# A change to a kernel

A Trainium2 kernel in raw Bass. Each change is traced through the code before it is run; then its result is given, and at the end why.

## The inputs

From the reference program:

~~~python
kernel_name = 'mk_hybrid_d1_jaxref_r4_8c7cec'
~~~

The reference program's inputs, by name, type and shape:

~~~text
L0_attn_a_x: float32 [4, 1024, 256]
L0_attn_a_Wd_q_w: float32 [256, 128]
L0_attn_a_Wd_q_b: float32 [128]
L0_attn_a_Wu_q_w: float32 [128, 256]
L0_attn_a_Wu_q_b: float32 [256]
L0_attn_a_Wq_r_w: float32 [128, 256]
L0_attn_a_Wq_r_b: float32 [256]
L0_attn_a_Wk_r_w: float32 [256, 256]
L0_attn_a_Wk_r_b: float32 [256]
L0_attn_a_Wd_kv_w: float32 [256, 128]
L0_attn_a_Wd_kv_b: float32 [128]
L0_attn_a_Wu_k_w: float32 [128, 256]
L0_attn_a_Wu_k_b: float32 [256]
L0_attn_a_Wu_v_w: float32 [128, 256]
L0_attn_a_Wu_v_b: float32 [256]
L0_attn_a_Wo_w: float32 [256, 256]
L0_attn_a_Wo_b: float32 [256]
L0_attn_b_W_x: float32 [256, 256]
L0_attn_b_W_z: float32 [256, 256]
L0_attn_b_W_params: float32 [96, 256]
L0_attn_b_conv_w: float32 [256, 1, 4]
L0_attn_b_W_dt: float32 [256, 64]
L0_attn_b_b_dt: float32 [256]
L0_attn_b_A_log: float32 [256, 16]
L0_attn_b_D_param: float32 [256]
L0_attn_b_W_out: float32 [256, 256]
L0_ffn_W_fc: float32 [1024, 256]
L0_ffn_W_proj: float32 [256, 1024]
~~~

## The kernel

This version passes the check below. Parts that the changes do not touch are left out, as marked.

~~~python
import numpy as np
from contextlib import ExitStack
import concourse.bass as bass
from concourse import mybir
F32 = mybir.dt.float32
BF16 = mybir.dt.bfloat16
I32 = mybir.dt.int32
ALU = mybir.AluOpType
ACT = mybir.ActivationFunctionType
AX_X = mybir.AxisListType.X
P = 128
B, S, D = 4, 1024, 256
# ... lines 13 to 15 left out
TPB = S // TW
# ... lines 17 to 20 left out
G = 4
NG = H // G
QT = S // P
# ... lines 24 to 27 left out
NS = 16
# ... lines 29 to 40 left out
            found[-1][2] += 1
        else:
            found.append([row, part, 1])
    return found
Q_RUNS, K_RUNS = runs_of(Q_PARTS), runs_of(K_PARTS)
STACK_LOAD = 16 * (len(K_RUNS) + 2 * len(Q_RUNS))
LIF_STEPS, BETA, THRESHOLD = 5, 0.9, 1.0
def spike_thresholds():
    f = np.float32
    def spikes(y):
        mem, count = f(0), 0
        for _ in range(LIF_STEPS):
            reset = f(mem - f(THRESHOLD) > 0)
            mem = f(f(f(f(BETA) * mem) + y) - f(reset * f(THRESHOLD)))
            count += int(mem - f(THRESHOLD) > 0)
        return count
    found = []
    for k in range(1, LIF_STEPS + 1):
        low, high = (int(np.array(v, f).view(np.int32)) for v in (0.0, 64.0))
        while high - low > 1:
            mid = (low + high) // 2
            if spikes(np.array(mid, np.int32).view(f)[()]) >= k:
                high = mid
            else:
                low = mid
        found.append(float(np.array(low, np.int32).view(f)))
    return found
THETA = spike_thresholds()
def by_itself(eng, waited):
    eng.sem_inc(waited, 1)
class Mem:
    def __init__(self, nc, ctx):
        self.nc, self.ctx = nc, ctx
        self.numbers = []
    def sb(self, name, shape, dt=F32, side=None):
        return self.ctx.enter_context(self.nc.sbuf_tensor(name, shape, dt, side=side))
    def bank(self, name):
        return self.ctx.enter_context(self.nc.psum_tensor(name, [P, TW], F32))
    def sem(self, name):
        sem = self.ctx.enter_context(self.nc.semaphore(name))
        self.numbers.append(sem.num)
        return sem
# ... lines 83 to 93 stand in the diff
    with ExitStack() as ctx:
        m = Mem(nc, ctx)
        ident, row_max, neg_max, neg_rest, neg_parts = (
            begun[n] for n in ("ident", "row_max", "neg_max", "neg_rest", "neg_parts"))
        norm = TokenNorm(m, x, ident, "_p")
        cosT = m.sb("cosT", [P, S])
        sinT = m.sb("sinT", [P, S])
        wdq = m.sb("wdq", [P, DC, LAT])
        wdkv = m.sb("wdkv", [P, DC, LAT])
        wq = m.sb("wq", [P, 2, D])
        wkc = m.sb("wkc", [P, D])
        wkr = m.sb("wkr", [P, DC, D])
        wv = m.sb("wv", [P, D])
        bv, bo, wo = m.sb("bv", [P, DC]), m.sb("bo", [P, D]), m.sb("wo_p", [P, DC, D])
        bv_wide = m.sb("bv_wide", [P, DC, P])
        bcol = m.sb("bcol", [P, 2 + 4 * SIDES])
        xn = m.sb("xn", [P, 2, DC, TW])
        ct = m.sb("ct", [P, 2, TW])
        rot = m.sb("rot", [P, SIDES, 4, TW])
        full = m.sb("full", [P, CHUNKS, TW])
        rest = m.sb("rest", [P, CHUNKS, TW])
        parts = m.sb("parts", [P, CHUNKS, 3, TW], BF16)
        tr_bank = [m.bank(f"tr_bank{c}") for c in range(DC)]
        bias_bank, lat_bank = m.bank("bias_bank"), m.bank("lat_bank")
        comp_banks, rot_banks = (ctx.enter_context(nc.psum_tensor(n, [P, DC, TW], F32)) for n in ("comp_banks", "rot_banks"))
        comp_bank, rot_bank = ([banks[:, c] for c in range(DC)] for banks in (comp_banks, rot_banks))
        ident_in, consts_in = m.sem("ident_in"), m.sem("consts_in")
        x_in = [m.sem("x_in0"), m.sem("x_in1")]
        bias_in, wide, bias_made, bias_kept = m.sem("bias_in"), m.sem("wide"), m.sem("bias_made"), m.sem("bias_kept")
        proj_ready, latent_kept, rotated = m.sem("proj_ready"), m.sem("latent_kept"), m.sem("rotated")
        summed, high_kept, mid_kept = m.sem("summed"), m.sem("high_kept"), m.sem("mid_kept")
        rest_ready, low_kept, v_kept = m.sem("rest_ready"), m.sem("low_kept"), m.sem("v_kept")
        stack_in, neg_in = m.sem("first_stack_in"), m.sem("first_neg_in")
        unit_ready, unit_max, top_ready, turned, neg_ready, neg_split, ones_set = (
            m.sem(n) for n in ("unit_ready", "unit_max", "top_ready", "first_turned", "first_neg", "first_split", "first_ones"))
        parts_out = [m.sem(f"parts_out{u}") for u in range(CHUNKS)]
        loads = [(wkr[:], io["Wk_r"].rearrange("(c p) n -> p c n", p=P)),
                 (wdkv[:], io["Wd_kv"].rearrange("(c p) n -> p c n", p=P)),
                 (wdq[:], io["Wd_q"].rearrange("(c p) n -> p c n", p=P)),
                 (bcol[:], io["bcol_attn"]), (cosT[:], io["cos"]), (sinT[:], io["sin"]),
                 (wq[:, 0, :], io["Wu_q"]), (wq[:, 1, :], io["Wq_r"]),
                 (wkc[:], io["Wu_k"]), (wv[:], io["Wu_v"])]
        bias_loads = [(bv[:], io["bv"]), (bo[:], io["bo"].partition_broadcast(P)),
                      (wo[:], io["Wo"].rearrange("(c p) n -> p c n", p=P))]
        CONSTS = 16 * len(loads)
        x_dram = io["x"].rearrange("b (i j p) d -> (b i) p j d", j=TW // P, p=P)
        KV, ROT_K, Q, V, COMP_K, ROT_Q, COMP_Q = 0, 1, 3, 4, 6, 8, 10
        UNITS = 12
# ... lines 142 to 147 stand in the diff
            return (1 - side) * DC
        @block.sync
        def _(sp):
            def load_x(t):
                if t >= 2:
                    sp.wait_ge(norm.scaled, BLOCKS * (t - 1))
                sp.dma_start(x[:, BLOCKS * t:BLOCKS * t + BLOCKS], x_dram[t]).then_inc(x_in[t % 2], 16)
            load_x(0)
            sp.dma_start(ident[:], io["ident"]).then_inc(ident_in, 16)
            for dst, src in loads[:4]:
                sp.dma_start(dst, src).then_inc(consts_in, 16)
            load_x(1)
            for dst, src in loads[4:]:
                sp.dma_start(dst, src).then_inc(consts_in, 16)
            load_x(2)
            for dst, src in bias_loads:
                sp.dma_start(dst, src).then_inc(bias_in, 16)
            for t in range(NT):
                b, half = t // TPB, t % TPB
                if t + 3 < NT:
                    load_x(t + 3)
                if t == TPB + 1:
                    for u in range(CHUNKS):
                        sp.wait_ge(parts_out[u], OUT * TPB)
                    for g in range(2):
                        load_stack(sp, split_scr, begun[f"qs{g}"], begun[f"ks{g}"], g, stack_in)
                for u in range(CHUNKS):
                    sp.wait_ge(low_kept, t * CHUNKS + u + 1)
                    side, c = 1 - u // DC, u % DC
                    for n in range(NG):
                        sp.dma_start(split_scr[(side * B + b) * NG + n, :, c * (HD // 2):(c + 1) * (HD // 2), :,
                                               half * TW:(half + 1) * TW].rearrange("s i j t -> (i j) s t"),
                                     parts[n * (P // NG):(n + 1) * (P // NG), u]).then_inc(parts_out[u], 16)
            sp.wait_ge(neg_split, 4)
            for part in range(3):
                sp.dma_start(begun["qs0"][SROWS + part:SROWS + part + 1, 0], neg_parts[:, 0, part, :]).then_inc(neg_in, 16)
            sp.wait_ge(stack_in, 2 * STACK_LOAD)
            sp.wait_ge(bias_in, 48)
            for u in range(CHUNKS):
                sp.wait_ge(parts_out[u], OUT * NT)
            sp.wait_ge(neg_in, 48)
        @block.gpsimd
        def _(pool):
            norm.start_pool(nc)
            pool.wait_ge(norm.set, 1)
            for g in range(2):
                nc.gpsimd.memset(begun[f"ks{g}"][SROWS:MROWS], 1.0).then_inc(ones_set, 1)
                pool.wait_ge(ones_set, g + 1)
# ... lines 196 to 211 left out
            nc.gpsimd.tensor_copy(neg_parts[:, 0, 0], neg_max[:, 0]).then_inc(neg_split, 1)
            pool.wait_ge(neg_split, 1)
            nc.gpsimd.tensor_tensor(neg_rest[:, 0], neg_max[:, 0], neg_parts[:, 0, 0], ALU.subtract).then_inc(neg_split, 1)
# ... lines 215 to 220 left out
        def _(pe):
# ... lines 222 to 226 left out
            def latent(t, u):
                if u == 0:
                    pe.wait_ge(latent_kept, t * 2 + 1)
                elif t:
# ... lines 231 to 236 left out
                    cols = slice(c * P, (c + 1) * P)
                    if side == 1:
                        if t:
                            pe.wait_ge(rotated, (t - 1) * SIDES * ROTS + ROTS + 2 * c + 2)
                        for k in range(DC):
                            mm = nc.tensor.matmul(rot_bank[c], wkr[:, k, cols], xn[:, t % 2, k],
                                                  start=(k == 0), stop=(k == DC - 1))
                    else:
                        pe.wait_ge(latent_kept, t * 2 + 2)
                        pe.wait_ge(rotated, t * SIDES * ROTS + 2 * c + 2)
                        mm = nc.tensor.matmul(rot_bank[c], wq[:, 1, cols], ct[:, 0], start=True, stop=True)
                    mm.then_inc(proj_ready, 1)
            def compact(t, side):
                for c in range(DC):
                    cols = slice(c * P, (c + 1) * P)
                    if side == 0 or t:
                        pe.wait_ge(summed, t * CHUNKS + (1 - side) * DC - DC + c + 1)
                    mm = nc.tensor.matmul(comp_bank[c], wkc[:, cols] if side == 1 else wq[:, 0, cols], ct[:, side],
                                          start=True, stop=True)
                    mm.then_inc(proj_ready, 1)
            def values(t):
                pe.wait_ge(latent_kept, t * 2 + 1)
                pe.wait_ge(norm.kept, t * DC + DC)
                for pair in range(2):
                    for j in range(2):
                        tok = slice((2 * pair + j) * P, (2 * pair + j + 1) * P)
                        mm = nc.tensor.matmul(tr_bank[pair][:, j * D:(j + 1) * D], ct[:, 1, tok], wv[:], start=True, stop=True)
                    mm.then_inc(proj_ready, 1)
            turn(0)
            pe.wait_ge(consts_in, CONSTS)
            for t in range(NT):
                pe.wait_ge(norm.kept, t * DC + DC)
                latent(t, 1)
                rotary(t, 1)
                latent(t, 0)
                values(t)
                compact(t, 1)
                if t + 1 < NT:
                    turn(t + 1)
                rotary(t, 0)
                compact(t, 0)
            pe.wait_ge(wide, 1)
            for c in range(DC):
# ... lines 280 to 286 stand in the diff
                elif n == 1:
                    pe.wait_ge(summed, NT * CHUNKS)
                else:
                    pe.wait_ge(unit_max, n - 1)
                for kh in range(2):
                    mm = nc.tensor.matmul(max_banks[n % 2][:, kh], begun["qs0"][0:SROWS, half, j, qt * P:(qt + 1) * P],
                                          begun["ks0"][0:SROWS, j, kh * TW:(kh + 1) * TW], start=True, stop=True)
                mm.then_inc(unit_ready, 1)
                if n == PAIRS // 2 + 2:
                    pe.wait_ge(v_kept, NT * 2)
                    pe.wait_ge(top_ready, 1)
                    nc.tensor.transpose(tr_bank[0][0:PAIRS // 2, 0:P], row_max[:, 0], ident[:]).then_inc(turned, 1)
        @block.scalar
        def _(act):
            nc.scalar.preload_act_table_set("natural_log_exp_and_others")
            def keep_xn(t):
                norm.keep(nc, act, t, tr_bank, lambda c: xn[:, t % 2, c])
            def keep_v(t):
                b, half = t // TPB, t % TPB
                for pair in range(2):
                    act.wait_ge(proj_ready, t * UNITS + V + pair + 1)
                    j = half * 4 + 2 * pair
                    nc.scalar.activation(vT[:, b * NG:(b + 1) * NG, j:j + 2, :].rearrange("p g j n -> p j g n"),
                                         tr_bank[pair][:].rearrange("p (j g n) -> p j g n", j=2, g=NG), ACT.Copy)\
                        .then_inc(v_kept, 1)
            def keep_latent(t, u):
                act.wait_ge(proj_ready, t * UNITS + (Q if u == 0 else KV) + 1)
                nc.scalar.activation(ct[:, u], lat_bank[:], ACT.Identity, bias=bcol[:, u:u + 1])\
                    .then_inc(latent_kept, 1)
            def high(t, side):
                for u in (parts_of(side), parts_of(side) + 1):
                    act.wait_ge(summed, t * CHUNKS + u + 1)
                    act.wait_ge(parts_out[u], OUT * t)
                    nc.scalar.activation(parts[:, u, 0], full[:, u], ACT.Copy).then_inc(high_kept, 1)
            def middle(t, side):
                for u in (parts_of(side), parts_of(side) + 1):
                    act.wait_ge(rest_ready, t * CHUNKS + u + 1)
                    nc.scalar.activation(parts[:, u, 1], rest[:, u], ACT.Copy).then_inc(mid_kept, 1)
            norm.guess(nc, act, 0)
            norm.scale(nc, act, 0, 0)
            norm.guess(nc, act, 1)
            keep_xn(0)
# ... lines 329 to 349 left out
        def _(dve):
# ... lines 351 to 353 left out
            def rotate(t, side):
                half = t % TPB
                bias = bcol[:, 2 + 4 * side:4 + 4 * side]
                cos, sin = (table[:, half * TW:(half + 1) * TW] for table in (cosT, sinT))
                r = rot[:, 1 - side]
                if t:
                    dve.wait_ge(summed, (t - 1) * CHUNKS + parts_of(side) + DC)
                for c, tables in enumerate(((cos, sin), (sin, cos))):
                    dve.wait_ge(proj_ready, t * UNITS + (ROT_K if side == 1 else ROT_Q) + c + 1)
                    for i, table in enumerate(tables):
                        nc.vector.scalar_tensor_tensor(r[:, 2 * c + i], rot_bank[c], bias[:, c:c + 1], table,
                                                       ALU.add, ALU.mult).then_inc(rotated, 1)
            def join(t, side):
                n = t * SIDES * ROTS + (1 - side) * ROTS
                bias = bcol[:, 4 + 4 * side:6 + 4 * side]
                r = rot[:, 1 - side]
                for c in range(DC):
                    dve.wait_ge(proj_ready, t * UNITS + (COMP_K if side == 1 else COMP_Q) + c + 1)
                    dve.wait_ge(rotated, n + (1 if c == 0 else 4))
                    nc.vector.scalar_tensor_tensor(comp_bank[c], comp_bank[c], bias[:, c:c + 1], r[:, 3 * c],
                                                   ALU.add, ALU.add).then_inc(rotated, 1)
                for c in range(DC):
                    u = parts_of(side) + c
                    dve.wait_ge(rotated, n + 5 + c)
                    if t:
                        dve.wait_ge(rest_ready, (t - 1) * CHUNKS + u + 1)
                        dve.wait_ge(high_kept, (t - 1) * CHUNKS + u + 1)
                    nc.vector.tensor_tensor(full[:, u], comp_bank[c], r[:, 2 - c], ALU.subtract if c == 0 else ALU.add)\
                        .then_inc(summed, 1)
            for t in range(2):
                statistics(t)
                norm.finish(nc, dve, t)
            dve.wait_ge(consts_in, CONSTS)
            for t in range(NT):
                rotate(t, 1)
                if t + 2 < NT:
                    statistics(t + 2)
                join(t, 1)
                if t + 2 < NT:
                    norm.finish(nc, dve, t + 2)
                rotate(t, 0)
                join(t, 0)
                if t == 0:
                    dve.wait_ge(bias_in, 48)
                    for c in range(DC):
                        ins = nc.vector.tensor_copy(bv_wide[:, c], bv[:, c:c + 1].to_broadcast([P, P]))
# ... lines 400 to 410 stand in the diff
                if n == PAIRS // 2 + 3:
# ... lines 412 to 418 stand in the diff
    for row, part, n in K_RUNS:
        eng.dma_start(k[row * HD:(row + n) * HD], k_in[part * HD:(part + n) * HD]).then_inc(done, 16)
    for row, part, n in Q_RUNS:
        for h in range(2):
            eng.dma_start(q[row * HD:(row + n) * HD, h], q_in[part * HD:(part + n) * HD, :, h * TW:(h + 1) * TW])\
                .then_inc(done, 16)
LOADED = 3
def early_heads(m):
    return {n: m.sb(n, shape, dt, side="right") for n, shape, dt in (
        ("recip_heads", [3 * H, B, S], BF16), ("o_in", [P, LOADED, DC, TW], F32), ("wo", [P, DC, D], F32),
        ("head_rows", [3 * H, D], F32), ("head_parts", [3 * H, D], BF16))}
def load_heads(sp, by_rows, o_in, t, done):
    b, half = t // TPB, t % TPB
    for c in range(DC):
        sp.dma_start(o_in[:, t % LOADED, c, :],
                     by_rows[b * H + c * (H // DC):b * H + (c + 1) * (H // DC), 0:HD, half * TW:(half + 1) * TW])\
            .then_inc(done, 16)
def split_recips(nc, dve, sums, parts, done):
    nc.vector.reciprocal(sums[:], sums[:]).then_inc(done, 1)
    dve.wait_ge(done, 1)
    nc.vector.tensor_copy(parts[:, 0], sums[:]).then_inc(done, 1)
    dve.wait_ge(done, 2)
    nc.vector.tensor_tensor(sums[:], sums[:], parts[:, 0], ALU.subtract).then_inc(done, 1)
    dve.wait_ge(done, 3)
    nc.vector.tensor_copy(parts[:, 1], sums[:]).then_inc(done, 1)
    dve.wait_ge(done, 4)
    nc.vector.tensor_tensor(parts[:, 2], sums[:], parts[:, 1], ALU.subtract).then_inc(done, 1)
def attend(nc, io, x, vT, split_scr, begun, o_scr, recip_scr, early, done_with):
    NGT = B * NG
    UNITS = G * QT * 2
# ... lines 449 to 462 stand in the diff
        EARLY = (B - 1) * H
        sums = m.sb("early_sums", [2 * EARLY, TW])
        recip_parts = m.sb("early_parts", [2 * EARLY, 3, TW], BF16)
        max_bank = [m.bank(f"max_bank{i}") for i in range(MB)]
        score_bank = [m.ctx.enter_context(nc.psum_tensor(f"score_bank{i}", [P, 2, TW], F32)) for i in range(2)]
        o_bank = m.bank("o_bank")
        ones_set, v_set = m.sem("ones_set"), m.sem("v_set")
        stack_in = [m.sem(f"stack_in{i}") for i in range(3)]
        max_ready, reduced, row_max_ready = m.sem("max_ready"), m.sem("reduced"), m.sem("row_max_ready")
        turned, neg_ready, neg_split = m.sem("turned"), m.sem("neg_ready"), m.sem("neg_split")
        max_rows_in = [m.sem(f"max_rows_in{i}") for i in range(2)]
        scores_ready, probs_ready, pv_done = m.sem("scores_ready"), m.sem("probs_ready"), m.sem("pv_done")
        o_kept = m.sem("o_kept")
        o_out = [m.sem(f"o_out{i}") for i in range(2)]
        sums_in, recip_split, recips_out, recips_in, early_in = (
            m.sem(n) for n in ("early_sums_in", "early_split", "early_out", "early_back", "early_heads"))
        by_rows = o_scr.rearrange("g (j r) t -> (g j) r t", r=2 * HD)
        pool_waited = m.sem("pool_waited_attend")
        recip_heads, o_in, head_rows, head_parts = (early[n] for n in ("recip_heads", "o_in", "head_rows", "head_parts"))
# ... lines 482 to 488 stand in the diff
                    body(it * 3 + r, r, it, True)
            body(NGT - 1, (NGT - 1) % 3, (NGT - 1) // 3, False)
        @block.sync
        def _(sp):
            sp.sem_clear(done_with)
            for h in range(2):
                sp.sem_inc(max_rows_in[h], 64 if h == 0 else 16)
                sp.sem_inc(o_out[h], 16)
            def load(g, r):
                load_stack(sp, split_scr, qs[r], ks[r], g, stack_in[r])
            def max_rows(g, r, h):
                sp.wait_ge(neg_split, g * 8 + 4 * h + 12)
                for part in range(3):
                    sp.dma_start(qs[r][SROWS + part:SROWS + part + 1, h], neg_parts[:, h, part, :]).then_inc(max_rows_in[h], 16)
            def o_to_dram(g, h):
                sp.wait_ge(o_kept, g * 2 + h + 3)
                sp.dma_start(o_scr[bass.ds(g, 1), :, h * TW:(h + 1) * TW].rearrange("a p t -> (a p) t"), o_sb[:, h])\
                    .then_inc(o_out[h], 16)
            def early_batches():
                for h in range(2):
                    sp.wait_ge(o_out[h], 16 * (NGT - 1) + 16)
                sp.dma_start(sums[:], by_rows[0:EARLY, HD, :].rearrange("g (h t) -> g h t", t=TW)).then_inc(sums_in, 16)
                for t in range(LOADED):
                    load_heads(sp, by_rows, o_in, t, early_in)
                for part in range(3):
                    sp.dma_start(head_rows[part * H:(part + 1) * H], io["head_of"]).then_inc(head_in, 16)
                sp.dma_start(early["wo"][:], io["Wo"].rearrange("(c p) n -> p c n", p=P)).then_inc(head_in, 16)
                sp.wait_ge(recip_split, 5)
                sp.dma_start(recip_scr[:, 0:EARLY].rearrange("s g (h t) -> (g h) s t", t=TW), recip_parts[:])\
                    .then_inc(recips_out, 16)
                sp.wait_ge(recips_out, 16)
                for part in range(3):
                    sp.dma_start(recip_heads[part * H:(part + 1) * H, 0:B - 1],
                                 recip_scr[part, 0:EARLY].rearrange("(b h) t -> h b t", h=H)).then_inc(recips_in, 16)
            def body(g, r, with_next=True, with_load=True):
                max_rows(g, r, 1)
                if with_load:
                    sp.wait_ge(scores_ready, g * 2 * STEPS + 1)
                    load(g + 2, (r + 2) % 3)
                if with_next:
                    max_rows(g + 1, (r + 1) % 3, 0)
                else:
# ... lines 531 to 533 left out
            for g in range(2):
                sp.sem_inc(stack_in[g], STACK_LOAD)
# ... lines 536 to 546 left out
        def _(pool):
            pool.sem_inc(neg_split, 12)
            nc.gpsimd.memset(vg[0][:, :, :, HD:], 1.0).then_inc(ones_set, 1)
            pool.wait_ge(ones_set, 1)
            def v_of(g, r):
                pool.wait_ge(pv_done, g * STEPS + STEPS)
                by_itself(pool, pool_waited)
                nc.gpsimd.tensor_copy(vg[r][:, :, :, 0:HD], vT[:, bass.ds(g, 1), :, :]
                                      .rearrange("p a k (j i) -> p (a k) j i", i=HD)).then_inc(v_set, 1)
            def split(g, h):
                n = g * 8 + 4 * h + 8
                pool.wait_ge(neg_ready, g * 2 + h + 1)
                pool.wait_ge(max_rows_in[h], g * 48 + 16)
                by_itself(pool, pool_waited)
                nc.gpsimd.tensor_copy(neg_parts[:, h, 0], neg_max[:, h]).then_inc(neg_split, 1)
                pool.wait_ge(neg_split, n + 1)
                nc.gpsimd.tensor_tensor(neg_rest[:, h], neg_max[:, h], neg_parts[:, h, 0], ALU.subtract)\
                    .then_inc(neg_split, 1)
                pool.wait_ge(neg_split, n + 2)
                by_itself(pool, pool_waited)
                nc.gpsimd.tensor_copy(neg_parts[:, h, 1], neg_rest[:, h]).then_inc(neg_split, 1)
                pool.wait_ge(neg_split, n + 3)
                nc.gpsimd.tensor_tensor(neg_parts[:, h, 2], neg_rest[:, h], neg_parts[:, h, 1], ALU.subtract)\
                    .then_inc(neg_split, 1)
            def add_biases(g):
                part = x[:, bass.ds(g * (T // P // NGT), T // P // NGT)]
                nc.gpsimd.tensor_tensor(part, part, begun["b_row"][:].unsqueeze(1).to_broadcast([P, T // P // NGT, D]), ALU.add)\
                    .then_inc(biased, 1)
            def body(g, r, it, with_next):
                split(g, 1)
                if with_next:
                    v_of(g + 1, (r + 1) % 3)
                    split(g + 1, 0)
                add_biases(g)
            v_of(0, 0)
            pool.wait_ge(v_set, 1)
            for i in (1, 2):
                nc.gpsimd.memset(vg[i][:, :, :, HD:], 1.0).then_inc(ones_set, 1)
                pool.wait_ge(ones_set, i + 1)
            nc.gpsimd.memset(ks[2][SROWS:MROWS], 1.0).then_inc(ones_set, 1)
            pool.wait_ge(ones_set, 4)
            groups(pool, body)
            pool.wait_ge(head_in, 16 * 4)
            nc.gpsimd.tensor_copy(head_parts[:], head_rows[:]).then_inc(head_set, 1)
        @block.tensor
# ... lines 592 to 598 stand in the diff
                pe.wait_ge(reduced, g * UNITS + a + 1)
                nc.tensor.matmul(max_bank[(r + a) % MB][:], qs[r][0:SROWS, half, j, qt * P:(qt + 1) * P],
                                 ks[r][0:SROWS, j, kh * TW:(kh + 1) * TW], start=True, stop=True)\
                    .then_inc(max_ready, 1)
            def turn(g, h, bank):
                pe.wait_ge(row_max_ready, g * 2 + h + 1)
                nc.tensor.transpose(bank[0:HU // 2, 0:P], row_max[:, h], ident[:]).then_inc(turned, 1)
            def scores(g, r, s, pair):
                pe.wait_ge(probs_ready, g * 2 * STEPS + 2 * s + pair + 1)
                qh, kt = s // QT, s % QT
                for j in (2 * pair, 2 * pair + 1):
                    mm = nc.tensor.matmul(score_bank[pair][:, j % 2], ks[r][0:MROWS, j, kt * P:(kt + 1) * P],
                                          qs[r][0:MROWS, qh, j, :], start=True, stop=True)
                mm.then_inc(scores_ready, 1)
            def body(g, r, it, with_next):
                for s in range(STEPS):
                    if s % QT == 0:
# ... lines 616 to 641 stand in the diff
                qh, kt = s // QT, s % QT
                if s == 0:
                    pe.wait_ge(v_set, g + 1)
                    pe.wait_ge(ones_set, 3)
                if kt == 0:
                    pe.wait_ge(o_kept, g * 2 + qh + 2)
                pe.wait_ge(probs_ready, g * 2 * STEPS + 2 * s + 4)
                for j in range(G):
# ... lines 650 to 656 stand in the diff
            act.sem_inc(probs_ready, 2)
            def body(g, r, it, with_next):
                for s in range(STEPS):
                    act.wait_ge(pv_done, g * STEPS + (3 * STEPS + s - 1))
                    for pair in range(2):
                        act.wait_ge(scores_ready, g * 2 * STEPS + 2 * s + pair + 2)
                        nc.scalar.activation(probs[:, s % 2, 2 * pair:2 * pair + 2], score_bank[pair][:], ACT.Exp,
                                             scale=SOFTMAX_SCALE).then_inc(probs_ready, 1)
# ... lines 665 to 672 stand in the diff
                dve.wait_ge(max_ready, g * UNITS + a + 1)
                nc.vector.tensor_reduce(mx[:, a // HU, a % HU:a % HU + 1], max_bank[(r + a) % MB][:], AX_X, ALU.max)\
                    .then_inc(reduced, 1)
            def both_halves(g, h):
                dve.wait_ge(reduced, g * UNITS + (h + 1) * HU + MB)
                nc.vector.tensor_reduce(row_max[:, h], mx[:, h].rearrange("p (u k) -> p u k", k=2), AX_X, ALU.max)\
                    .then_inc(row_max_ready, 1)
            def negate(g, h, bank):
                dve.wait_ge(turned, g * 2 + h + 1)
                dve.wait_ge(neg_split, g * 8 + 4 * h + 4)
                nc.vector.tensor_scalar(neg_max[:, h], bank[0:HU // 2, 0:P], -1.0, None, ALU.mult)\
                    .then_inc(neg_ready, 1)
            def keep_o(g, qh):
                dve.wait_ge(pv_done, g * STEPS + (3 * STEPS + (qh + 1) * QT))
                dve.wait_ge(o_out[qh], g * 16 + 16)
                nc.vector.tensor_copy(o_sb[:, qh], o_bank[:]).then_inc(o_kept, 1)
            def body(g, r, it, with_next):
                for s in range(STEPS):
                    for i in range(4):
                        if i == 3 and s == TURN_NOW:
                            negate(g, 1, turn_bank(r, s))
                        if i == 3 and s == TURN_NEXT and with_next:
                            negate(g + 1, 0, turn_bank(r, s))
                        if i == 3 and s == 0 and r > 0:
# ... lines 697 to 711 stand in the diff
class TokenNorm:
    def __init__(self, m, x, ident, tag, scaled_x=None):
        self.x, self.ident = x, ident
        self.stats, self.moments = m.sb("stats" + tag, [P, BLOCKS, 6]), m.sb("moments" + tag, [P, BLOCKS, 2])
        self.log_var, self.guess_rs, self.step, self.rs, self.neg_mean = (
            m.sb(n + tag, [P, BLOCKS]) for n in ("log_var", "guess_rs", "step", "rs", "neg_mean"))
        self.eps_col = m.sb("eps_col" + tag, [P, 1])
        self.scaled_x = m.sb("scaled_x" + tag, [P, BLOCKS, D]) if scaled_x is None else scaled_x
        self.set, self.counted, self.moments_made, self.guessed, self.stepped, self.factors, self.scaled, self.turned, self.kept = (
            m.sem(n + tag) for n in ("norm_set", "counted", "moments_made", "guessed", "stepped", "factors", "scaled",
                                     "turned", "kept"))
    def start_pool(self, nc):
        nc.gpsimd.memset(self.eps_col[:], EPS).then_inc(self.set, 1)
    def statistics(self, nc, dve, k, t):
        if k:
            dve.wait_ge(self.guessed, 2 * k)
        for b in range(BLOCKS):
            nc.vector.bn_stats(self.stats[:, b], self.x[:, BLOCKS * t + b]).then_inc(self.counted, 1)
        for b in range(BLOCKS):
            dve.wait_ge(self.counted, BLOCKS * k + b + 1)
            nc.vector.bn_aggr(self.moments[:, b], self.stats[:, b]).then_inc(self.moments_made, 1)
    def guess(self, nc, act, k):
        if k:
            act.wait_ge(self.factors, k)
        else:
            act.wait_ge(self.set, 1)
        act.wait_ge(self.moments_made, BLOCKS * k + BLOCKS)
        nc.scalar.activation(self.log_var[:], self.moments[:, :, 1], ACT.Ln, bias=self.eps_col[:]).then_inc(self.guessed, 1)
        act.wait_ge(self.guessed, 2 * k + 1)
        nc.scalar.activation(self.guess_rs[:], self.log_var[:], ACT.Exp, scale=-0.5).then_inc(self.guessed, 1)
    def finish(self, nc, dve, k):
        dve.wait_ge(self.guessed, 2 * k + 2)
        nc.vector.scalar_tensor_tensor(self.step[:], self.moments[:, :, 1], EPS, self.guess_rs[:], ALU.add, ALU.mult)\
            .then_inc(self.stepped, 1)
        dve.wait_ge(self.stepped, 3 * k + 1)
        nc.vector.scalar_tensor_tensor(self.step[:], self.step[:], -0.5, self.guess_rs[:], ALU.mult, ALU.mult)\
            .then_inc(self.stepped, 1)
        dve.wait_ge(self.stepped, 3 * k + 2)
        if k:
            dve.wait_ge(self.scaled, BLOCKS * k)
        nc.vector.scalar_tensor_tensor(self.rs[:], self.step[:], 1.5, self.guess_rs[:], ALU.add, ALU.mult)\
            .then_inc(self.stepped, 1)
# ... lines 754 to 763 left out
    def turn(self, nc, pe, k, banks):
        for b in range(BLOCKS):
            pe.wait_ge(self.scaled, BLOCKS * k + b + 1)
            for c in range(DC):
                mm = nc.tensor.transpose(banks[c][:, b * P:(b + 1) * P], self.scaled_x[:, b, c * P:(c + 1) * P], self.ident[:])
# ... lines 769 to 774 left out
def merge_heads(nc, io, x, o_scr, recip_scr, early, xn, ident, more_loads):
    with ExitStack() as ctx:
# ... lines 777 to 784 left out
        norm = TokenNorm(m, x, ident, "_mh")
# ... lines 786 to 795 left out
        def _(sp):
            sp.dma_start(sums[:], by_rows[HEADS0:, HD, :].rearrange("g (h t) -> g h t", h=PT)).then_inc(sums_in, 16)
            sp.dma_start(ident[:], io["ident"]).then_inc(ident_in, 16)
# ... lines 799 to 811 left out
        def _(pe):
            def spread_tile(t):
                b, half = t // TPB, t % TPB
# ... lines 815 to 818 left out
                for c in range(DC):
                    nc.tensor.matmul(spread_bank[c][:], head_parts[:, c * P:(c + 1) * P],
                                     recip_heads[:, b, half * TW:(half + 1) * TW], start=True, stop=True).then_inc(spread, 1)
# ... lines 822 to 885 left out
    begun = {n: m.sb(n, shape, dt, side="right") for n, shape, dt in (
        ("d_diag", [P, DC, P], F32), ("rec_diag", [P, DC * NS, P], F32), ("ones", [P, 1], F32),
        ("small_any", [P, 1], F32), ("small_int", [1, 1], I32), ("par", [R + 2 * NS, TW], F32),
        ("dt", [P, 2, DC, TW], F32), ("u0", [P, DC, TW], F32), ("bc", [P, BC, 2, TW], F32))}
# ... lines 890 to 905 left out
def feed_forward(nc, x, tag, given, ident, out=None, xn_first=None, io=None, xn_scan=None, xn_scr=None, more_loads=(), w=None,
# ... lines 907 to 909 left out
    with ExitStack() as ctx:
# ... lines 911 to 915 left out
        own = TokenNorm(m, x, ident, tag + "o")
# ... lines 917 to 925 left out
        if begun is not None:
# ... lines 927 to 936 left out
            forth = TokenNorm(m, x, ident, tag + "s")
# ... lines 938 to 979 left out
        def _(pool):
            own.start_pool(nc)
            if begun is not None:
# ... lines 983 to 987 left out
                nc.gpsimd.tensor_tensor(begun["rec_diag"][:], ident[:].unsqueeze(1).to_broadcast([P, DC * NS, P]),
# ... lines 989 to 991 left out
        def _(pe):
# ... lines 993 to 1006 left out
            for t in range(NT):
# ... lines 1008 to 1020 left out
                if t + 1 < NT:
                    if t and begun is not None:
                        pe.wait_ge(forth.kept, DC * t)
                    elif t:
# ... lines 1025 to 1109 left out
        def _(dve):
# ... lines 1111 to 1127 left out
            def make_weights():
                for c in range(DC):
                    nc.vector.tensor_scalar(begun["d_diag"][:, c], ident[:], w["d_par"][:, c:c + 1], None, ALU.mult)\
# ... lines 1131 to 1145 left out
                nc.vector.tensor_reduce(begun["small_any"][:], neg_a.rearrange("p c n -> p (c n)"), AX_X, ALU.add)\
# ... lines 1147 to 1185 left out
def scan_weights(m, io):
    w = {n: m.sb(n + "_s", shape) for n, shape in (
        ("wx", [P, DC, D]), ("wz", [P, DC, D]), ("wout", [P, DC, D]), ("wpar", [P, DC, R + 2 * NS]), ("wdt", [R, D]),
        ("wtap", [P, TAPS, DC, D]), ("b_dt", [P, DC]), ("d_par", [P, DC]), ("ident", [P, P]), ("decay", [P, 6, DC, NS]))}
# ... lines 1190 to 1195 left out
def scan(nc, io, x, xn, xn_scr, w, begun, bc_scr, next_loads, xn_next):
# ... lines 1197 to 1202 left out
    with ExitStack() as ctx:
# ... lines 1204 to 1216 left out
        norm = TokenNorm(m, x, w["ident"], "_nx", e_part[:].rearrange("p c (j d) -> p (c j) d", d=D))
# ... lines 1218 to 1231 left out
        UNITS = NT * NS
# ... lines 1233 to 1268 left out
        def _(pool):
# ... lines 1270 to 1289 left out
            for g in range(UNITS):
                if g + AHEAD < UNITS:
# ... lines 1292 to 1295 left out
        def _(pe):
# ... lines 1297 to 1300 left out
            def parameters(t):
# ... lines 1302 to 1304 left out
                elif t == TPB:
# ... lines 1306 to 1389 left out
            for g in range(UNITS - LAG, UNITS):
# ... lines 1391 to 1395 left out
        def _(act):
# ... lines 1397 to 1503 left out
            keep_state(UNITS - 2)
            keep_state(UNITS - 1)
        @block.vector
        def _(dve):
# ... lines 1508 to 1562 left out
            def tiles(with_small):
                scale(0, 0, with_small)
                for t in range(NT):
                    more = t + 1 < NT
                    for n in range(NS):
# ... lines 1568 to 1572 left out
                        if g + 1 < UNITS:
# ... lines 1574 to 1597 left out
            if on_dve(UNITS - 1):
                weigh(UNITS - 1)
# ... lines 1600 to 1602 left out
def lay_out(v):
# ... lines 1604 to 1614 left out
    out = {
        "x": at("x"), "ident": np.eye(P, dtype=np.float32),
# ... lines 1617 to 1628 left out
def program(nc, io, out):
# ... lines 1630 to 1634 left out
    with ExitStack() as ctx:
        x = ctx.enter_context(nc.sbuf_tensor("x", [P, T // P, D], F32))
        merging = ExitStack()
        with ExitStack() as first:
            vT = first.enter_context(nc.sbuf_tensor("vT", [P, B * NG, QT, G * HD], F32))
# ... lines 1640 to 1643 left out
        with ExitStack() as second:
# ... lines 1645 to 1648 left out
            ident = w["ident"]
            with ExitStack() as feed:
                given = feed_weights(Mem(nc, feed), io, "_f1")
                merge_heads(nc, io, x, o_scr, recip_scr, early, given[2], ident, given[3])
                merging.close()
                begun = first_scan_tile(m)
                feed_forward(nc, x, "_f1", given[:3], ident, io=io, xn_scan=xn_scan, xn_scr=xn_scr, more_loads=loads, w=w,
# ... lines 1656 to 1663 left out
            feed_forward(nc, x, "_f2", (wfc_last, wpr_last, xn_last), ident, out=out, xn_first=xn_next)
# ... lines 1665 to 1674 left out
~~~

## The check

Each version is built for the chip and then run in the instruction-level simulator with its race detector on. The run must end, and the outputs must be finite and agree with the reference within bounds. A version can fail by a data race, a semaphore race, a deadlock, NaN or inf, wrong values, a read of memory that it has not written, or a refusal by the build. The simulator fills memory that was never written with NaN and refuses most reads of bytes that still belong to an earlier tile. The race detector takes semaphore waits and drains, with what follows from them, as order. Queue order serves between TensorE's matmuls and transposes, except in the row-tile case below; on another engine it does not order a compute instruction's write after an earlier compute instruction's read, whatever the distance. It also counts as data races, when nothing orders them, two engines on one PSUM bank and 32-partition quadrant, reads included; two matmuls from different row tiles of one tiling mode into one bank and quadrant; and two Pool instructions in which different Q7 cores both read or both write the same 16 partitions, the cores being counted from each operand's start partition. A wait on an engine's compute instruction covers its earlier compute instructions. Most reads of SBUF or PSUM bytes last written under another tensor's name are refused, padding included.

## Change 1, to the kernel above

~~~diff
--- before.py
+++ after.py
@@ -83,11 +83,12 @@
     def semaphores(self):
         assert self.numbers == list(range(self.numbers[0], self.numbers[-1] + 1))
         return range(self.numbers[0], self.numbers[-1] + 1)
+AHEAD_STEPS = 12
 def first_groups(m):
     units = G * QT
     return {n: m.sb(n, shape, dt) for n, shape, dt in (
         ("qs0", [P, 2, G, TW], BF16), ("qs1", [P, 2, G, TW], BF16), ("ks0", [P, G, S], BF16), ("ks1", [P, G, S], BF16),
-        ("ident", [P, P], F32), ("row_max", [P, 2, units // 2], F32), ("neg_max", [units // 2, 2, P], F32),
+        ("ident", [P, P], F32), ("mx", [P, 2, units], F32), ("row_max", [P, 2, units // 2], F32), ("neg_max", [units // 2, 2, P], F32),
         ("neg_rest", [units // 2, 2, P], F32), ("neg_parts", [units // 2, 2, 3, P], BF16), ("b_row", [P, D], F32))}
 def project(nc, io, x, vT, split_scr, begun):
     SIDES = 2
@@ -142,6 +143,7 @@
         ROTS = 6
         OUT = 16 * NG
         PAIRS = G * QT
+        FIRST_PAIRS = 2 * AHEAD_STEPS
         max_banks = (rot_banks, comp_banks)
         block = ctx.enter_context(nc.Block())
         def parts_of(side):
@@ -280,7 +282,7 @@
                 mm = nc.tensor.matmul(bias_bank[:, 0:D], bv_wide[:, c], wo[:, c], start=(c == 0), stop=(c == DC - 1))
             mm.then_inc(bias_made, 1)
             pe.wait_ge(stack_in, 2 * STACK_LOAD)
-            for n in range(PAIRS):
+            for n in range(FIRST_PAIRS):
                 half, j, qt = n // (PAIRS // 2), n % (PAIRS // 2) // 4, n % 4
                 if n == 0:
                     pe.wait_ge(rotated, (NT - 1) * SIDES * ROTS + ROTS + 4)
@@ -400,11 +402,15 @@
                     ins.then_inc(wide, 1)
             dve.wait_ge(bias_made, 1)
             nc.vector.tensor_tensor(begun["b_row"][:], bias_bank[:, 0:D], bo[:], ALU.add).then_inc(bias_kept, 1)
-            for n in range(PAIRS):
+            for n in range(FIRST_PAIRS):
                 half, i = n // (PAIRS // 2), n % (PAIRS // 2)
                 dve.wait_ge(unit_ready, n + 1)
-                nc.vector.tensor_reduce(row_max[:, half, i:i + 1], max_banks[n % 2][:].rearrange("p a t -> p (a t)"),
-                                        AX_X, ALU.max).then_inc(unit_max, 1)
+                if half == 0:
+                    nc.vector.tensor_reduce(row_max[:, 0, i:i + 1], max_banks[n % 2][:].rearrange("p a t -> p (a t)"),
+                                            AX_X, ALU.max).then_inc(unit_max, 1)
+                else:
+                    nc.vector.tensor_reduce(begun["mx"][:, 1, 2 * i:2 * i + 2], max_banks[n % 2][:], AX_X, ALU.max)\
+                        .then_inc(unit_max, 1)
                 if n == PAIRS // 2 - 1:
                     dve.wait_ge(unit_max, n + 1)
                     nc.vector.sem_inc(top_ready, 1)
@@ -412,7 +418,7 @@
                     dve.wait_ge(turned, 1)
                     nc.vector.tensor_scalar(neg_max[:, 0], tr_bank[0][0:PAIRS // 2, 0:P], -1.0, None, ALU.mult)\
                         .then_inc(neg_ready, 1)
-            dve.wait_ge(unit_max, PAIRS)
+            dve.wait_ge(unit_max, FIRST_PAIRS)
         return m.semaphores()
 def load_stack(eng, split_scr, q, k, g, done):
     q_in, k_in = (split_scr[bass.ds(g + side * B * NG, 1)].rearrange("a s r j t -> (a s r) j t") for side in range(2))
@@ -449,14 +455,15 @@
     HU = UNITS // 2
     STEPS = 2 * QT
     MB = 3
-    TURN_NOW, TURN_NEXT = 2, 10
+    STILL = STEPS - AHEAD_STEPS
+    TURN_NOW, TURN_NEXT = STILL, STILL + QT
     with ExitStack() as ctx:
         m = Mem(nc, ctx)
         qs = [begun["qs0"], begun["qs1"], m.sb("qs2", [P, 2, G, TW], BF16)]
         ks = [begun["ks0"], begun["ks1"], m.sb("ks2", [P, G, S], BF16)]
         vg = [m.sb(f"vg{i}", [P, QT, G, 2 * HD]) for i in range(3)]
         probs = m.sb("probs", [P, 2, G, TW])
-        mx = m.sb("mx", [P, 2, HU])
+        mx = begun["mx"]
         ident, row_max, neg_max, neg_rest, neg_parts = (
             begun[n] for n in ("ident", "row_max", "neg_max", "neg_rest", "neg_parts"))
         o_sb = m.sb("o_sb", [P, 2, TW])
@@ -482,7 +489,11 @@
         head_in, head_set, biased = m.sem("head_in"), m.sem("head_set"), m.sem("biased")
         block = ctx.enter_context(nc.Block())
         def turn_bank(r, s):
-            return max_bank[(r + 1 + 4 * (s + 1)) % MB]
+            return max_bank[(r + 4 * (s + 1 + AHEAD_STEPS)) % MB]
+        def maxima_of(g, r, s, i):
+            if s < STILL:
+                return g, r, 4 * (s + AHEAD_STEPS) + i
+            return g + 1, (r + 1) % 3, 4 * (s - STILL) + i
         def groups(eng, body):
             with eng.Fori(0, (NGT - 1) // 3) as it:
                 for r in range(3):
@@ -592,7 +603,7 @@
         def _(pe):
             pe.sem_inc(scores_ready, 1)
             pe.sem_inc(pv_done, 3 * STEPS)
-            pe.sem_inc(max_ready, UNITS)
+            pe.sem_inc(max_ready, 4 * AHEAD_STEPS)
             pe.sem_inc(turned, 1)
             def for_max(g, r, a):
                 half, j, qt, kh = a // HU, a % HU // 8, a % 8 // 2, a % 2
@@ -616,26 +627,26 @@
                         pe.wait_ge(max_rows_in[s // QT], g * 48 + 64)
                     if s == QT:
                         pe.wait_ge(ones_set, 4)
-                    if s == 0 and with_next:
+                    if s == STILL and with_next:
                         pe.wait_ge(stack_in[(r + 1) % 3], it * STACK_LOAD + STACK_LOAD * (1 + (r + 1) // 3))
                     for pair in range(2):
                         scores(g, r, s, pair)
-                        if with_next:
+                        if with_next or s < STILL:
                             if s in (TURN_NOW + 1, TURN_NEXT + 1) and pair == 0:
                                 pe.wait_ge(neg_ready, g * 2 + (2 if s == TURN_NOW + 1 else 3))
-                            for_max(g + 1, (r + 1) % 3, 4 * s + pair)
-                    if with_next:
-                        for_max(g + 1, (r + 1) % 3, 4 * s + 2)
+                            for_max(*maxima_of(g, r, s, pair))
+                    if with_next or s < STILL:
+                        for_max(*maxima_of(g, r, s, 2))
                     if s > 0:
                         pv(g, r, s - 1)
                     elif r > 0:
                         pv(g - 1, r - 1, STEPS - 1)
                     if s == TURN_NOW or s == TURN_NEXT and with_next:
                         if with_next:
-                            pe.wait_ge(reduced, g * UNITS + UNITS + 4 * s + 2 + MB)
+                            pe.wait_ge(reduced, g * UNITS + 4 * (s + AHEAD_STEPS) + 2 + MB)
                         turn(g if s == TURN_NOW else g + 1, 1 if s == TURN_NOW else 0, turn_bank(r, s))
-                    if with_next:
-                        for_max(g + 1, (r + 1) % 3, 4 * s + 3)
+                    if with_next or s < STILL:
+                        for_max(*maxima_of(g, r, s, 3))
                 if r == 2 or not with_next:
                     pv(g, r, STEPS - 1)
             def pv(g, r, s):
@@ -650,7 +661,6 @@
                     mm = nc.tensor.matmul(o_bank[32 * j:32 * j + 32, :], vg[r][:, kt, j], probs[:, s % 2, j],
                                           start=(kt == 0), stop=(kt == QT - 1))
                 mm.then_inc(pv_done, 1)
-            pe.wait_ge(ones_set, 1)
             groups(pe, body)
         @block.scalar
         def _(act):
@@ -665,8 +675,8 @@
             groups(act, body)
         @block.vector
         def _(dve):
-            dve.sem_inc(reduced, MB + UNITS)
-            dve.sem_inc(row_max_ready, 2)
+            dve.sem_inc(reduced, MB + 4 * AHEAD_STEPS)
+            dve.sem_inc(row_max_ready, 1)
             dve.sem_inc(neg_ready, 1)
             dve.sem_inc(o_kept, 2)
             def maximum(g, r, a):
@@ -697,15 +707,15 @@
                             keep_o(g - 1, 1)
                         if i == 3 and s == QT:
                             keep_o(g, 0)
-                        if with_next:
-                            maximum(g + 1, (r + 1) % 3, 4 * s + i)
-                        elif s == 4 and i == 0:
+                        if with_next or s < STILL:
+                            maximum(*maxima_of(g, r, s, i))
+                        elif s == QT + 1 and i == 0:
                             dve.wait_ge(sums_in, 16)
                             split_recips(nc, dve, sums, recip_parts, recip_split)
-                    if s == QT - 1 and with_next:
+                    if s == STILL - 1:
+                        both_halves(g, 1)
+                    if s == STILL + QT - 1 and with_next:
                         both_halves(g + 1, 0)
-                if with_next:
-                    both_halves(g + 1, 1)
                 if r == 2 or not with_next:
                     keep_o(g, 1)
             groups(dve, body)
~~~

### Trace

1. Hunks in order.
 - `AHEAD_STEPS = 12`; `mx` [P, 2, 32] joins the tiles made by `first_groups`.
 - `FIRST_PAIRS` = 24 in `project`; the PE pair loop shrinks from 32 to 24.
 - The DVE loop also runs 24 pairs; half 1 now reduces into `begun["mx"][:, 1, 2i:2i+2]` instead of `row_max[:, 1]`; its end wait becomes `unit_max` 24.
 - `attend`: `STILL` = 4, `TURN_NOW, TURN_NEXT` = 4, 12; `mx` is taken from `begun`; new `turn_bank` and `maxima_of`.
 - PE: `max_ready` starts at 48; the stack wait moves to s = 4; `for_max` arguments and `reduced` waits change; `pe.wait_ge(ones_set, 1)` goes.
 - DVE: `reduced` starts at 51, `row_max_ready` at 1; the last group's reciprocals move to s = 9; `both_halves` calls move.

2. Sizes. `o_bank[32 * j:32 * j + 32]` against `2 * HD` columns of `vg` gives HD = 16. UNITS = 64, HU = 32, STEPS = 16, PAIRS = 32. The loop `(NGT - 1) // 3` with r in 0..2 keeps r = g % 3, and the last body has r = 0. Old and new `mx` have the same shape, since `units` = 32 = HU. The tile moves 256 bytes per partition into an earlier scope, a small growth; the total cannot be formed.

3. Does `project` compute what `attend` assumes? Pair n covers units 2n and 2n+1: n = 16 gives half 1, j 0, qt 0, and unit 32 gives half 1, j 0, qt 0, kh 0. Pair 23 ends at unit 47. The half 1 reduce takes [P, 2, 512] from one PSUM tensor and writes [P, 2], columns 2i and 2i+1, which is `a % HU` for kh = 0 and 1. It is one PSUM input with fp32 output, like `both_halves` in form. The first unit left is 48 = 4 * 12. Agreed.

4. Do the events inside the shortened project loop still occur? The PE transposes at n = 18, the DVE raises `top_ready` at n = 15 and negates at n = 19; all are below 24. Bank reuse waits on `unit_max >= n - 1`, still raised once per pair. The closing `dve.wait_ge(unit_max, FIRST_PAIRS)` covers all `mx` writes before the next block reads them.

5. Numbering in `attend`. Let U = 64g + 4(s + 12) + i. For s < 4, `maxima_of` gives group g, a = 48..63; for s >= 4 it gives g + 1, a = 4(s - 4) + i, which is the same U. The bank `(r + a) % MB` equals U % 3, because 64 % 3 = 1. After unit U is reduced, `reduced` reads U + 4 (start 51 at U = 48). `for_max` waits for U + 1, thus for unit U - 3, the former user of that bank. First trip: U = 48 waits 49, satisfied by 51; U = 51 waits 52, after unit 48 is reduced. `maximum` waits for U + 1 on `max_ready`, which is 49 after the first matmul. Consistent through U = 1023 in the last body, s = 3.

6. Does the transpose collide with a bank being read? At s = 4 or 12 `turn_bank` is the bank of next step's i = 0, which is this step's i = 1 bank. The PE waits `64g + 4 * (s + 12) + 2 + MB`, i.e. U of i = 1 plus 4: that unit is reduced. The i = 3 matmul uses the bank of i = 0. The next write of the turned bank is at s = 5 or 13, pair 0, behind `neg_ready >= 2g + 2` or `2g + 3`. `neg_ready` starts at 1; `negate(0, 1)` makes 2, `negate(1, 0)` makes 3. In the last body there is no `reduced` wait, but `turn(15, 1)` waits `row_max_ready` 32, raised by `both_halves(15, 1)` after its wait for all 64 units. No later matmul uses these banks. Safe.

7. Row maxima. `both_halves(g, 1)` after s = 3 waits 64g + 67, which is unit 63's count; at g = 0 it reads columns 0..15 from `project` and 16..31 from steps 0..3, all written under the name `mx`. `both_halves(g + 1, 0)` after s = 11 waits 64(g + 1) + 35, the count of its unit 31. `row_max_ready` goes 1, 2, 3; `turn(0, 1)` asks 2 and `turn(1, 0)` asks 3.

8. Write after read on the DVE queue: is `mx[:, 1]` overwritten while `both_halves(g, 1)` may be reading? The next half 1 write is at s = 12; before it, `negate(g, 1)` at s = 4 waits on `turned`, which follows `row_max_ready`. For `mx[:, 0]`, read after s = 11, `negate(g + 1, 0)` at s = 12 comes before the rewrite in the next body at s = 4. `row_max` is rewritten only after the negate that waited for its transpose. Ordered by semaphores, not queue.

9. `neg_max` and the Pool. `negate(g, 1)` needs `neg_split` 8g + 8, the previous half 1 split's end. `negate(g + 1, 0)` needs 8g + 12, the end of split(g, 0). Start 12 fits. `split(0, 1)` waits `neg_ready` 2, then raises 12 to 16; `max_rows(0, 0, 1)` wants 16. PE at s = 8 wants `max_rows_in[1]` 64 = 16 + 48. That chain starts at PE s = 4, so no cycle.

10. Stack buffers. Steps 0..3 now read `qs[r]`, `ks[r]` of group g, whose load was waited for at s = 4 of body g - 1, or in `project` for group 0. `load(g + 2)` overwrites group g - 1's buffers and waits `scores_ready` 32g + 1, the end of all scores of g - 1; the late maxima of g - 1 are issued at its steps 0..3, before the last of those scores, and the wait covers earlier PE instructions. At body 0, s = 4, `stack_in[1]` has the `STACK_LOAD` added at the start.

11. The removed `ones_set >= 1` wait. It came before the maxima, which read only rows 0:SROWS. `pv` waits `ones_set` 3 and `v_set`; the `ks[2]` ones are covered by the wait for 4 at s = 8 of group 0, long before group 2's scores. Groups 0 and 1 have their ones from `project`. Nothing is uncovered.

12. Cycles with `keep_o`. `keep_o(g - 1, 1)` at s = 0, i = 3 follows the PE's `pv` at s = 0, issued before its i = 3 matmul; `keep_o(g, 0)` at s = 8 is alike. The relative order of turn, keep, turn was 2, 8, 10 and is 4, 8, 12, so SP's sequence meets the same order. In the last body the DVE waits for `sums_in` at s = 9; if SP sends `max_rows(15, 0, 1)` first, that needs the negate at s = 4, which precedes. A wait left at s = 4, i = 0 would have blocked; s = 9 does not. It also follows `keep_o(15, 0)`, so PE's `pv` at s = 9 has its `o_kept`. The three SP lines after `else:` are left out; no printed line conflicts.

13. Weighing. Counts, banks and rewrites all close. The riskiest new access is `both_halves(0, 1)` over an `mx` filled by two blocks; the wait for `unit_max` 24 and then `reduced` 67 closes it. Remaining doubt is the left-out SP lines and SBUF room. The forecast is a pass.

Verdict before the run: it passes the check (chance of passing: 90 in 100).

### Result

The version passed the check.

## Why change 1 passed

A near version deadlocked:

~~~text
DeadlockException: Deadlock detected!
simulate(): machine quiescent with 12 timeline(s) still parked — deadlock:
  Core 0: SP waits for PL, PL waits for DVE, DVE waits for SP.
  The program has branches, so an instruction said to be still to come may never run.
  Core 0: SP is stuck at I-2164 (DMACopy, kernel.py:513): neg_split (Sem149) is 132 and must be >= 136. PL I-2434 (TensorCopy, kernel.py:572) would add 1, but comes 1 instruction after I-2433, where PL is stuck; 3 more instructions would add to it.
[cut]
~~~

From that version to this one:

~~~diff
--- before.py
+++ after.py
@@ -710,5 +710,5 @@
                         if with_next or s < STILL:
                             maximum(*maxima_of(g, r, s, i))
-                        elif s == STILL and i == 0:
+                        elif s == QT + 1 and i == 0:
                             dve.wait_ge(sums_in, 16)
                             split_recips(nc, dve, sums, recip_parts, recip_split)
~~~

The place most easily broken is the last body, g = 15, where the DVE queue also does the reciprocals. `negate(g, 1, turn_bank(r, s))` now runs at `s == TURN_NOW`, which is s = 4 (`STILL`), i = 3. The reciprocals begin with `dve.wait_ge(sums_in, 16)`.

In the near version that wait stood at s = 4, i = 0, ahead of the negate on the same in-order queue. `sums_in` comes from a DMA in `early_batches`. SP was stuck before it at the `DMACopy` of `max_rows(15, r, 1)`, whose wait is `g * 8 + 4 * h + 12` = 136. `neg_split` stood at 132, because Pool's `split(15, 1)` waits for `neg_ready` 32, which only that negate supplies. The message prints this ring: SP for PL, PL for DVE, DVE for SP. That the parked DVE wait is the one on `sums_in` is likely; its line is cut.

`elif s == QT + 1 and i == 0:` puts the wait at s = 9, after the negate. It also comes after `keep_o(g, 0)` at s = 8, so PE gets its `o_bank` back.

The deciding rule comes from code and message: a queue must not wait for something that needs a later instruction of its own.

On a chip. No chip run of this version is shown, and a pass in the simulator leaves that open.

The trace in hindsight. The forecast was right, and step 12 decided it: it placed `max_rows(15, 0, 1)` before `sums_in` and noted that a wait at s = 4, i = 0 would have blocked. Recounted: 15 * 8 + 4 + 12 = 136, and the negate at s = 4 precedes s = 9.

The order in step 12, "was 2, 8, 10 and is 4, 8, 12", is right for the turn, keep and turn that it names; the other keep in the loop, at s = 0, precedes all three in both versions.

Step 12 rested in part on the left-out SP lines after `else:`, and step 2 on an unformed space total; the pass settles both doubts for the simulator.

To carry over. When a change moves an instruction to a later step of an engine's loop, check each other wait on that queue that now comes before it, in the last, special iteration too, and follow what must happen for that wait to be met.
